# A change to a kernel

A Trainium2 kernel in raw Bass. Each change is traced through the code before it is run; then its result is given, and at the end why.

## The inputs

From the reference program:

~~~python
kernel_name = 'mk_flamingo_gated_d1_seqx_r8_21f7b5'
~~~

The reference program's inputs, by name, type and shape:

~~~text
x: float32 [64, 64, 256]
ctx_2048: float32 [64, 64, 256]
g_xattn: float32 [1]
g_ffn: float32 [1]
L0_xattn_Wq: float32 [256, 256]
L0_xattn_Wk: float32 [256, 256]
L0_xattn_Wv: float32 [256, 256]
L0_ffn_w_gate: float32 [1024, 256]
L0_ffn_w_up: float32 [1024, 256]
L0_ffn_w_down: float32 [256, 1024]
~~~

## The kernel

This version passes the check below.

~~~python
import concourse.bass as bass
from concourse import mybir
from contextlib import ExitStack
F32 = mybir.dt.float32
F32R = mybir.dt.float32r
F16 = mybir.dt.float16
BF16 = mybir.dt.bfloat16
I32 = mybir.dt.int32
ALU = mybir.AluOpType
ACT = mybir.ActivationFunctionType
AX = mybir.AxisListType
BATCH, SEQ, DIM = 64, 64, 256
HEADS, HD = 32, 8
HIDDEN = 1024
P = 128
PAIRS = BATCH * SEQ // P
GROUP = 4
GROUPS = PAIRS // GROUP
KD = DIM // P
CH = HIDDEN // P
GRP_T = 8
ROUNDS = 2
TPR = GRP_T // ROUNDS
VW = 2 * HD
KROW = 4 * HD
LN_EPS, RMS_EPS = 1e-5, 1e-6
RSQRT_BITS = float(0x5F3759DF - (1 << 22))
NEWTON = 3
SCALE = float(HD) ** -0.5
FFN_PIECES = [
    [("D", 0, 0), ("D", 0, 1), ("D", 1, 0), ("D", 1, 1), ("D", 2, 0), ("D", 2, 1)],
    [("D", 3, 0), ("D", 3, 1), ("G", 0), ("U", 0), ("G", 1), ("U", 1)],
    [("G", 2), ("U", 2), ("G", 3), ("U", 3), ("G", 4), ("U", 4)],
    [("G", 5), ("U", 5), ("G", 6), ("U", 6), ("G", 7), ("U", 7)],
]
FIRST_PIECES = [[], [(kind, c) for c in range(3) for kind in "GU"], [(kind, c) for c in range(3, 6) for kind in "GU"],
                [(kind, c) for c in range(6, CH) for kind in "GU"]]
class Step:
    def __init__(self, turn, half, q):
        self.turn, self.half, self.q = turn, half, q
        self.grp = turn * 2 + half
    def back(self, n):
        place = GROUP * self.half + self.q - n
        turns, place = divmod(place, 2 * GROUP)
        return Step(self.turn + turns, place // GROUP, place % GROUP)
    def exists(self):
        return 0 <= GROUP * self.grp + self.q < PAIRS
    def done(self, back=0, per=1):
        return self.grp * (GROUP * per) + per * (self.q - back + 1)
    def part(self, n, per):
        return self.grp * (GROUP * per) + (per * self.q + n)
    def group_count(self, per_group, back, extra=0):
        return self.grp * per_group + (extra - per_group * back)
    def pair(self):
        return GROUP * self.grp + self.q
    def ring(self, n):
        return (GROUP * self.half + self.q) % n
    def pieces(self):
        if self.grp == 1:
            return FIRST_PIECES[self.q] + [None] * (6 - len(FIRST_PIECES[self.q]))
        out = []
        for piece in FFN_PIECES[self.q]:
            back = 2 if piece[0] == "D" else 1
            ok = 0 <= self.grp - back < GROUPS
            out.append(piece if ok else None)
        return out
def slots(emit):
    for i in range(PAIRS + 2 * GROUP):
        group, q = divmod(i, GROUP)
        emit(Step(group // 2, group % 2, q))
def run(work, pair, *more):
    if pair.exists():
        work(pair, *more)
FIRST = Step(0, 0, 0)
def is_first(s):
    return (s.grp, s.q) == (0, 0)
FILL_PAIRS = 7
AHEAD = 2
def filling(s):
    return 0 <= GROUP * s.grp + s.q < FILL_PAIRS
def feeding(s):
    return GROUP * s.grp + s.q >= GROUP + 3
def wait(eng, sem, value):
    if not isinstance(value, int) or value > 0:
        eng.wait_ge(sem, value)
def flamingo_block(nc, x, ctx_in, g_attn, g_ffn, w_qkv, w_up, w_down, out):
    x_t = x.rearrange("(i t b) s d -> i t (b s) d", b=P // SEQ, t=2 * GROUP)
    c_t = ctx_in.rearrange("(i t b) s d -> i t (b s) d", b=P // SEQ, t=2 * GROUP)
    out_g = out.rearrange("(i g t b) s d -> i g (b s) t d", b=P // SEQ, t=GROUP, g=2)
    wqkv_d = w_qkv.rearrange("(k p) n -> p k n", p=P)
    wup_d = w_up.rearrange("(k p) n -> p k n", p=P)
    wdn_d = w_down.rearrange("(k p) n -> p k n", p=P)
    stack = ExitStack()
    with stack:
        def sb(name, shape, dt=F32):
            return stack.enter_context(nc.sbuf_tensor(name, shape, dt))
        def sem(name):
            return stack.enter_context(nc.semaphore(name))
        wqkv_hi, wqkv_lo = (sb(f"wqkv_{n}", [P, KD, 3 * DIM], F32R) for n in ("hi", "lo"))
        wup_hi, wup_lo = (sb(f"wup_{n}", [P, KD, 2 * HIDDEN], F32R) for n in ("hi", "lo"))
        wdn_hi, wdn_lo = (sb(f"wdn_{n}", [P, CH, DIM], F32R) for n in ("hi", "lo"))
        stage = sb("stage", [P, 2, 1024])
        ident32 = sb("ident32", [P, P])
        ident16 = sb("ident16", [P, P], F16)
        neg_half = sb("neg_half", [P, 1])
        one_and_half = sb("one_and_half", [P, 1])
        eps = sb("eps", [P, 1])
        gates = sb("gates", [P, 2])
        tgates = sb("tgates", [P, 2])
        ffn_gate = sb("ffn_gate", [P, 1])
        xbuf = sb("xbuf", [P, 8, DIM])
        cbuf = sb("cbuf", [P, 4, DIM])
        st1, mv1, ve1, rstd1 = sb("st1", [P, 6]), sb("mv1", [P, 2]), sb("ve1", [P, 1]), sb("rstd1", [P, 1])
        st2, mv2, ve2, rstd2 = sb("st2", [P, 6]), sb("mv2", [P, 2]), sb("ve2", [P, 1]), sb("rstd2", [P, 1])
        spare = sb("spare", [P, 2])
        xn = sb("xn", [P, 2, DIM])
        tT_hi, tT_lo = (sb(f"tT_{n}", [P, 2 * KD, P], F32R) for n in ("hi", "lo"))
        sq = sb("sq", [P, 2 * DIM])
        ss, half_ms, rqk, nt = (sb(n, [P, 2 * HEADS]) for n in ("ss", "half_ms", "rqk", "nt"))
        qk32 = sb("qk32", [P, 2 * DIM])
        q4 = sb("q4", [P, HEADS, 4, HD], F16)
        kz_flat = sb("kz", [P, GRP_T * 2 * 2 * 2 * KROW], F16)
        kz = kz_flat[:, :].rearrange("p (g a u z c d) -> p g a u z c d", a=2, u=2, z=2, c=4, d=HD)
        qT = sb("qT", [P, GRP_T, 2, SEQ], F16)
        kT = sb("kT", [P, 2, GRP_T, 2, SEQ], F16)
        vz_flat = sb("vz", [P, 2 * HEADS // 2 * 2 * 2 * VW])
        vz = vz_flat[:, :].rearrange("p (u t b a c) -> p u t b a c", u=2, b=2, a=2, c=VW)
        p32 = sb("p32", [P, ROUNDS, 2, 512])
        oT = sb("oT", [P, 512])
        asum = sb("asum", [P, DIM])
        rinv = sb("rinv", [P, HEADS])
        xr = sb("xr", [P, 8, DIM])
        yn = sb("yn", [P, 2, DIM])
        yT_hi, yT_lo = (sb(f"yT_{n}", [P, 2, KD, 512], F32R) for n in ("hi", "lo"))
        hb = sb("hb", [P, 3, 512])
        h_hi, h_lo = (sb(f"h_{n}", [P, CH, 512], F32R) for n in ("hi", "lo"))
        obuf = sb("obuf", [P, GROUP, DIM])
        bank = [stack.enter_context(nc.psum_tensor(f"bank{i}", [P, 512], F32)) for i in range(8)]
        ffn_ps = bank[0:3]
        tr_ps, qk_ps, o_ps = bank[3:6]
        s_ps = bank[6:8]
        def qk_bank(s):
            return ffn_ps[2] if filling(s) and s.q % 2 else qk_ps
        def v_ps(s):
            return (ffn_ps[0] if filling(s) else tr_ps)[:, 0:DIM]
        y_ps = s_ps[1][:, 0:DIM]
        def kz_rows(low, a):
            return kz[:, :, a, :, a, 2 * low:2 * low + 2, :]
        def k32(a):
            k = qk32[:, DIM:2 * DIM].rearrange("p (g u a d) -> p g u a d", u=2, a=2, d=HD)
            return k[:, :, :, a, :].unsqueeze(3).broadcast_to([P, GRP_T, 2, 2, HD])
        def ffn_bank(piece):
            kind, n = piece[0], piece[1]
            return ffn_ps[(n if kind == "D" else GROUP + 2 * n + (kind == "U")) % 3]
        names = """x_in0 x_in1 x_in2 x_in3 c_in0 c_in1 c_in2 c_in3 w_in0 w_in1 gate_in out_stored
            zeroed kz_zeroed ident_made const_made w_hi w_lo tanh_g gate_half
            bn1 mv1_done ve1_done rstd1_done xn_done tr_done tT_hi_done tT_lo_done qk_done v_done
            sq_done ss_done half_ms_done seeded newton nt1 nt2 nt3 norm_done hi_q hi_k lo_q lo_k qT_done kT_done
            v_taken s_done p_done pv_done oT_done o_done rinv_done attn_done x1_done bn2 mv2_done ve2_done rstd2_done yn_done
            y_tr yT_hi_done yT_lo_done up_done tanh_done gt_done h_done h_hi_done h_lo_done
            down_done out_ready""".split()
        S = {n: sem(n) for n in names}
        x_in = [S[f"x_in{i}"] for i in range(4)]
        c_in = [S[f"c_in{i}"] for i in range(4)]
        w_in = [S[f"w_in{i}"] for i in range(2)]
        pieces = [(wqkv_d[:, k, :], wqkv_hi[:, k, :], wqkv_lo[:, k, :]) for k in range(KD)]
        for k in range(KD):
            for u in range(2):
                c = slice(u * HIDDEN, (u + 1) * HIDDEN)
                pieces.append((wup_d[:, k, c], wup_hi[:, k, c], wup_lo[:, k, c]))
        for u in range(2):
            c = slice(4 * u, 4 * u + 4)
            flat = "p k n -> p (k n)"
            pieces.append((wdn_d[:, c, :], wdn_hi[:, c, :].rearrange(flat), wdn_lo[:, c, :].rearrange(flat)))
        QKV_PIECES, UP_PIECES = KD, 3 * KD
        def staged(i):
            return stage[:, i % 2, 0:pieces[i][1].shape[1]]
        def split_in_slot(s):
            i = QKV_PIECES + s.pair()
            return [i] if i < len(pieces) else []
        block = stack.enter_context(nc.Block())
        @block.sync
        def _(sp):
            def load_weights(i):
                if i >= 2:
                    sp.wait_ge(S["w_lo"], i - 1)
                dst = staged(i)
                if i >= UP_PIECES:
                    dst = dst.rearrange("p (k n) -> p k n", n=DIM)
                sp.dma_start(dst, pieces[i][0]).then_inc(w_in[i % 2], 16)
            def load_pair(s):
                pair = GROUP * s.half + s.q
                wait(sp, S["x1_done"], s.done(8))
                wait(sp, S["tr_done"], s.done(4))
                sp.dma_start(xbuf[:, s.ring(8), :], x_t[s.turn, pair, :, :]).then_inc(x_in[s.q], 16)
                sp.dma_start(cbuf[:, s.q, :], c_t[s.turn, pair, :, :]).then_inc(c_in[s.q], 16)
            def flip_q(s):
                wait(sp, S["s_done"], s.done(1, ROUNDS))
                sp.wait_ge(S["lo_q"], s.done())
                sp.dma_start(qT[:, :, :, :].rearrange("p g b n -> p g (b n)"), q4[:, :, :, :].rearrange("p h c d -> p (h c d)"),
                             transpose=True).then_inc(S["qT_done"], 16)
            def flip_k(s):
                sp.wait_ge(S["lo_k"], s.done())
                for b in range(2):
                    rows = slice(SEQ * b, SEQ * (b + 1))
                    sp.dma_start(kT[:, b, :, :, :].rearrange("p g a m -> p (g a) m"), kz_flat[rows, :],
                                 transpose=True).then_inc(S["kT_done"], 16)
            def emit(s):
                if s.pair() + AHEAD >= GROUP:
                    run(load_pair, s.back(-AHEAD))
                if QKV_PIECES <= s.pair() < len(pieces) - 2:
                    load_weights(s.pair() + 2)
                run(flip_q, s.back(2))
                run(flip_k, s.back(2))
            load_pair(Step(0, 0, 0))
            load_weights(0)
            load_weights(1)
            for q in range(1, GROUP):
                load_pair(Step(0, 0, q))
            for col, g in enumerate((g_attn, g_ffn)):
                sp.dma_start(gates[:, col:col + 1], g.partition_broadcast(P)).then_inc(S["gate_in"], 16)
            load_weights(2)
            load_weights(3)
            for i in range(PAIRS + 2):
                group, q = divmod(i, GROUP)
                emit(Step(group // 2, group % 2, q))
        @block.tensor
        def _(pe):
            mm = nc.tensor.matmul
            def product(o, left, right, first, last):
                (lh, ll), (rh, rl) = left, right
                mm(o, lh, rh, start=first, stop=False)
                mm(o, lh, rl, start=False, stop=False)
                return mm(o, ll, rh, start=False, stop=last)
            def transposes(s):
                pe.wait_ge(c_in[s.q], s.group_count(16, -1))
                if not filling(s.back(1)):
                    wait(pe, S["v_taken"], s.done(1))
                pe.wait_ge(S["xn_done"], s.done())
                for k in range(KD):
                    nc.tensor.transpose(tr_ps[:, k * P:(k + 1) * P], xn[:, s.ring(2), k * P:(k + 1) * P],
                                        ident32[:, :])
                for k in range(KD):
                    last = nc.tensor.transpose(tr_ps[:, (KD + k) * P:(KD + k + 1) * P],
                                               cbuf[:, s.q, k * P:(k + 1) * P], ident32[:, :])
                last.then_inc(S["tr_done"], 1)
            def project(s, part):
                if is_first(s):
                    pe.wait_ge(S["w_lo"], QKV_PIECES)
                pe.wait_ge(S["tT_hi_done"], s.done())
                pe.wait_ge(S["tT_lo_done"], s.done())
                def one(o, source, col):
                    for k in range(KD):
                        last = product(o, (tT_hi[:, KD * source + k, :], tT_lo[:, KD * source + k, :]),
                                       (wqkv_hi[:, k, col:col + DIM], wqkv_lo[:, k, col:col + DIM]),
                                       k == 0, k == KD - 1)
                    return last
                if part == "qk":
                    wait(pe, S["norm_done"], s.done(2 if filling(s) else 1))
                    one(qk_bank(s)[:, 0:DIM], 0, 0)
                    one(qk_bank(s)[:, DIM:2 * DIM], 1, DIM).then_inc(S["qk_done"], 1)
                else:
                    wait(pe, S["v_taken"], s.done(1))
                    one(v_ps(s), 1, 2 * DIM).then_inc(S["v_done"], 1)
            def scores(s, r):
                if r == 0:
                    pe.wait_ge(S["qT_done"], s.done(0, 16))
                    pe.wait_ge(S["kT_done"], s.done(0, 32))
                    wait(pe, S["p_done"], s.done(1, 2 * ROUNDS))
                    wait(pe, S["yT_lo_done"], s.done(2))
                else:
                    pe.wait_ge(S["p_done"], s.part(2, 2 * ROUNDS))
                for tt in range(TPR):
                    g = TPR * r + tt
                    for b in range(2):
                        for u in range(2):
                            rows = slice(SEQ * u, SEQ * (u + 1))
                            o = s_ps[u][:, :].rearrange("p (t b n) -> p t b n", t=TPR, b=2)
                            last = mm(o[:, tt, b, :], kT[rows, b, g, :, :].rearrange("p a m -> p (a m)"), qT[rows, g, b, :], start=True, stop=True)
                last.then_inc(S["s_done"], 1)
            def attend(s, r):
                if r == 0:
                    pe.wait_ge(S["v_taken"], s.done())
                    wait(pe, S["attn_done"], s.done(1))
                pe.wait_ge(S["p_done"], s.part(2 * r + 2, 2 * ROUNDS))
                for k in range(TPR // 2):
                    for b in range(2):
                        for j in range(4):
                            tt, u = 2 * k + j // 2, j % 2
                            t = 2 * (TPR * r + tt) + u
                            col = (TPR // 2 * r + k) * P + b * SEQ
                            last = mm(o_ps[32 * j:32 * j + 32, col:col + SEQ],
                                      vz[:, s.ring(2), t, b, :, :].rearrange("p a c -> p (a c)"),
                                      p32[:, r, u, tt * P + b * SEQ:tt * P + (b + 1) * SEQ], start=True, stop=True)
                last.then_inc(S["pv_done"], 1)
            def out_transposes(s):
                pe.wait_ge(S["oT_done"], s.done())
                for k in range(4):
                    cols = slice(k * P, (k + 1) * P)
                    last = nc.tensor.transpose(o_ps[:, cols], oT[:, cols], ident32[:, :])
                last.then_inc(S["o_done"], 1)
            def y_transposes(s):
                pe.wait_ge(S["yn_done"], s.done())
                pe.wait_ge(S["p_done"], s.done(-1, 2 * ROUNDS) if s.back(-1).exists() else 2 * ROUNDS * PAIRS)
                for k in range(KD):
                    last = nc.tensor.transpose(y_ps[:, k * P:(k + 1) * P], yn[:, s.ring(2), k * P:(k + 1) * P],
                                               ident32[:, :])
                last.then_inc(S["y_tr"], 1)
            def ffn_piece(s, i):
                piece = s.pieces()[i]
                if piece is None:
                    return
                if piece[0] == "D":
                    _, j, part = piece
                    if (j, part) == (0, 0):
                        pe.wait_ge(S["gt_done"], s.group_count(CH, 1))
                        if s.grp == 2:
                            pe.wait_ge(S["w_lo"], len(pieces))
                    if j >= 3 and part == 0:
                        pe.wait_ge(S["out_ready"], s.group_count(GROUP, 2, j - 2))
                    o = ffn_bank(piece)[:, 0:DIM]
                    tok = slice(j * P, (j + 1) * P)
                    for c in range(CH // 2 * part, CH // 2 * (part + 1)):
                        if j == 0:
                            pe.wait_ge(S["h_lo_done"], s.group_count(CH, 2, c + 1))
                        last = product(o, (h_hi[:, c, tok], h_lo[:, c, tok]), (wdn_hi[:, c, :], wdn_lo[:, c, :]),
                                       c == 0, c == CH - 1)
                    if part:
                        last.then_inc(S["down_done"], 1)
                    return
                up, c = piece[0] == "U", piece[1]
                if c == 0 and not up:
                    pe.wait_ge(S["yT_hi_done"], s.group_count(GROUP, 0))
                    pe.wait_ge(S["yT_lo_done"], s.group_count(GROUP, 0))
                    if s.grp == 1:
                        pe.wait_ge(S["w_lo"], UP_PIECES)
                n = 2 * c + up
                if s.grp == 1 and n == 1:
                    pe.wait_ge(S["norm_done"], FILL_PAIRS // 2 * 2)
                if s.grp == 1 and n == 2:
                    pe.wait_ge(S["v_taken"], FILL_PAIRS)
                if n < 3:
                    wait(pe, S["out_ready"], s.group_count(GROUP, 2, n + 2) if s.grp > 1 else 0)
                elif up:
                    pe.wait_ge(S["gt_done"], s.group_count(CH, 1, c))
                else:
                    pe.wait_ge(S["h_done"], s.group_count(CH, 1, c - 1))
                col = slice(up * HIDDEN + c * P, up * HIDDEN + (c + 1) * P)
                half = 1 - s.half
                for k in range(KD):
                    last = product(ffn_bank(piece)[:, :], (wup_hi[:, k, col], wup_lo[:, k, col]),
                                   (yT_hi[:, half, k, :], yT_lo[:, half, k, :]), k == 0, k == KD - 1)
                last.then_inc(S["up_done"], 1)
            pe.wait_ge(S["ident_made"], 2)
            def emit_filling(s):
                run(transposes, s)
                run(attend, s.back(3), 1)
                run(y_transposes, s.back(4))
                run(project, s, "qk")
                run(out_transposes, s.back(3))
                run(scores, s.back(2), 0)
                run(project, s, "v")
                run(scores, s.back(2), 1)
                run(attend, s.back(2), 0)
            def emit(s):
                if filling(s):
                    emit_filling(s)
                    return
                if not filling(s.back(1)):
                    run(project, s.back(1), "qk")
                run(attend, s.back(3), 1)
                run(y_transposes, s.back(4))
                if not filling(s.back(1)):
                    run(project, s.back(1), "v")
                ffn_piece(s.back(2), 0)
                run(out_transposes, s.back(3))
                run(transposes, s)
                run(scores, s.back(2), 0)
                ffn_piece(s.back(2), 1)
                ffn_piece(s.back(2), 2)
                run(scores, s.back(2), 1)
                run(attend, s.back(2), 0)
                ffn_piece(s.back(2), 3)
                ffn_piece(s.back(2), 4)
                ffn_piece(s.back(2), 5)
            slots(emit)
        @block.scalar
        def _(act):
            def split_weights(i):
                act.wait_ge(w_in[i % 2], 16 * (i // 2 + 1))
                nc.scalar.activation(pieces[i][1], staged(i), ACT.Copy).then_inc(S["w_hi"], 1)
            def split_more(s):
                for i in split_in_slot(s):
                    split_weights(i)
            def exps(s, r):
                act.wait_ge(S["s_done"], s.part(r + 1, ROUNDS))
                for u in range(2):
                    nc.scalar.activation(p32[:, r, u, :], s_ps[u][:, :], ACT.Exp, scale=SCALE).then_inc(S["p_done"], 1)
            def t_hi(s):
                act.wait_ge(S["tr_done"], s.done())
                nc.scalar.activation(tT_hi[:, :, :].rearrange("p k n -> p (k n)"), tr_ps[:, :],
                                     ACT.Copy).then_inc(S["tT_hi_done"], 1)
            def take_v(s):
                act.wait_ge(S["v_done"], s.done())
                wait(act, S["pv_done"], s.done(2, ROUNDS))
                for b in range(2):
                    heads = v_ps(s)[SEQ * b:SEQ * (b + 1), :].rearrange("p (t a d) -> p t a d", a=2, d=HD)
                    for a in range(2):
                        last = nc.scalar.activation(vz[SEQ * a:SEQ * (a + 1), s.ring(2), :, b, a, 0:HD], heads[:, :, a, :],
                                                    ACT.Copy)
                last.then_inc(S["v_taken"], 1)
            def squares(s):
                act.wait_ge(S["qk_done"], s.done())
                nc.scalar.activation(sq[:, :], qk_bank(s)[:, :], ACT.Square, scale=float(HD) ** -0.5).then_inc(S["sq_done"], 1)
            def y_hi(s):
                act.wait_ge(S["y_tr"], s.done())
                nc.scalar.activation(yT_hi[:, s.half, :, s.q * P:(s.q + 1) * P],
                                     y_ps.rearrange("p (k n) -> p k n", k=KD),
                                     ACT.Copy).then_inc(S["yT_hi_done"], 1)
            def k_high(s):
                act.wait_ge(S["norm_done"], s.done())
                wait(act, S["kT_done"], s.done(1, 32))
                for a in range(2):
                    last = nc.scalar.activation(kz_rows(0, a), k32(a), ACT.Copy)
                last.then_inc(S["hi_k"], 1)
            def take_oT(s):
                act.wait_ge(S["pv_done"], s.done(0, ROUNDS))
                nc.scalar.activation(oT[:, :], o_ps[:, :], ACT.Copy).then_inc(S["oT_done"], 1)
            def ffn_event(s, i):
                piece = s.pieces()[i]
                if piece is None or piece[0] == "D":
                    return
                c = piece[1]
                if piece[0] == "G":
                    act.wait_ge(S["up_done"], s.group_count(2 * CH, 1, 2 * c + 1))
                    wait(act, S["h_lo_done"], s.group_count(CH, 1, max(c - 2, 0)))
                    nc.scalar.activation(hb[:, c % 3, :], ffn_bank(piece)[:, :], ACT.Tanh,
                                         scale=0.5).then_inc(S["tanh_done"], 1)
                else:
                    act.wait_ge(S["h_done"], s.group_count(CH, 1, c + 1))
                    nc.scalar.activation(h_hi[:, c, :], hb[:, c % 3, :], ACT.Copy).then_inc(S["h_hi_done"], 1)
            def store_out(s):
                if s.grp >= 2:
                    if s.q == 1:
                        last = s.grp - 2 == GROUPS - 1
                        for j in range(GROUP) if last else (None,):
                            rows = slice(0, GROUP) if j is None else slice(j, j + 1)
                            act.wait_ge(S["out_ready"], s.group_count(GROUP, 2, rows.stop))
                            act.dma_start(out_g[s.turn - 1, s.half, :, rows, :],
                                          obuf[:, rows, :]).then_inc(S["out_stored"], 16)
                    elif s.q == 2:
                        act.wait_ge(S["out_stored"], s.group_count(16, 1))
            for i in range(QKV_PIECES):
                split_weights(i)
            def squash_gates():
                act.wait_ge(S["gate_in"], 32)
                nc.scalar.activation(tgates[:, :], gates[:, :], ACT.Tanh).then_inc(S["tanh_g"], 1)
            def emit_filling(s):
                if not is_first(s):
                    run(t_hi, s)
                run(take_oT, s.back(3))
                run(y_hi, s.back(4))
                run(take_v, s.back(1))
                run(squares, s)
                run(k_high, s.back(1))
                run(exps, s.back(2), 0)
                split_more(s)
                run(exps, s.back(2), 1)
            def emit(s):
                if filling(s):
                    emit_filling(s)
                    return
                if not filling(s.back(1)):
                    run(squares, s.back(1))
                run(take_oT, s.back(3))
                run(y_hi, s.back(4))
                run(take_v, s.back(1))
                ffn_event(s.back(2), 0)
                run(t_hi, s)
                run(exps, s.back(2), 0)
                ffn_event(s.back(2), 1)
                run(k_high, s.back(1))
                ffn_event(s.back(2), 2)
                store_out(s.back(2))
                run(exps, s.back(2), 1)
                ffn_event(s.back(2), 4)
                ffn_event(s.back(2), 3)
                ffn_event(s.back(2), 5)
            run(t_hi, FIRST)
            squash_gates()
            act.wait_ge(S["zeroed"], 2)
            act.wait_ge(S["kz_zeroed"], 1)
            slots(emit)
            act.wait_ge(S["out_stored"], 16 * (GROUPS - 1 + GROUP))
        @block.vector
        def _(dve):
            v = nc.vector
            v.memset(one_and_half[:, :], 1.5)
            v.memset(neg_half[:, :], -0.5).then_inc(S["const_made"], 1)
            v.memset(vz_flat[:, :], 0.0).then_inc(S["zeroed"], 1)
            def split_weights(i):
                dve.wait_ge(S["w_hi"], i + 1)
                v.tensor_tensor(pieces[i][2], staged(i), pieces[i][1].bitcast(F32), ALU.subtract).then_inc(S["w_lo"], 1)
            def split_more(s):
                for i in split_in_slot(s):
                    split_weights(i)
            def first_stats(s):
                dve.wait_ge(x_in[s.q], s.group_count(16, -1))
                v.bn_stats(st1[:, :], xbuf[:, s.ring(8), :]).then_inc(S["bn1"], 1)
            def first_mean(s):
                dve.wait_ge(S["bn1"], s.done())
                v.memset(spare[:, 0:1], 0.0)
                v.bn_aggr(mv1[:, :], st1[:, :]).then_inc(S["mv1_done"], 1)
            def first_norm(s):
                dve.wait_ge(S["rstd1_done"], s.done())
                v.tensor_scalar(xn[:, s.ring(2), :], xbuf[:, s.ring(8), :], mv1[:, 0:1], rstd1[:, 0:1],
                                ALU.subtract, ALU.mult).then_inc(S["xn_done"], 1)
            def t_lo(s):
                dve.wait_ge(S["tT_hi_done"], s.done())
                flat = "p k n -> p (k n)"
                v.tensor_tensor(tT_lo[:, :, :].rearrange(flat), tr_ps[:, :],
                                tT_hi[:, :, :].rearrange(flat).bitcast(F32), ALU.subtract).then_inc(S["tT_lo_done"], 1)
            def sums_of_squares(s):
                dve.wait_ge(S["sq_done"], s.done())
                v.tensor_reduce(ss[:, :], sq[:, :].rearrange("p (h d) -> p h d", d=HD), AX.X, ALU.add).then_inc(S["ss_done"], 1)
            def half_means(s):
                dve.wait_ge(S["ss_done"], s.done())
                v.tensor_scalar(half_ms[:, :], ss[:, :], RMS_EPS, 0.5, ALU.add, ALU.mult).then_inc(S["half_ms_done"], 1)
            def guess(s):
                dve.wait_ge(S["half_ms_done"], s.done())
                v.tensor_scalar(rqk[:, :].bitcast(I32), half_ms[:, :].bitcast(I32), -0.5, RSQRT_BITS,
                                ALU.mult, ALU.add).then_inc(S["seeded"], 1)
            def qk_norm(s):
                dve.wait_ge(S["newton"], s.done(0, NEWTON))
                wait(dve, S["lo_k"], s.done(1))
                v.tensor_tensor(qk32[:, :].rearrange("p (h d) -> p h d", d=HD),
                                qk_bank(s)[:, :].rearrange("p (h d) -> p h d", d=HD),
                                rqk[:, :].unsqueeze(2).broadcast_to([P, 2 * HEADS, HD]), ALU.mult).then_inc(S["norm_done"], 1)
            q32 = qk32[:, 0:DIM].rearrange("p (h d) -> p h d", d=HD).unsqueeze(2).broadcast_to([P, HEADS, 2, HD])
            def q_high(s):
                dve.wait_ge(S["norm_done"], s.done())
                wait(dve, S["qT_done"], s.done(1, 16))
                v.tensor_copy(q4[:, :, 0:4:2, :], q32).then_inc(S["hi_q"], 1)
            def q_low(s):
                dve.wait_ge(S["hi_q"], s.done())
                v.tensor_tensor(q4[:, :, 1:4:2, :], q32, q4[:, :, 0:4:2, :], ALU.subtract).then_inc(S["lo_q"], 1)
            def inverses(s):
                dve.wait_ge(S["o_done"], s.done())
                v.reciprocal(rinv[:, :], o_ps[:, :].rearrange("p (h c) -> p h c", c=VW)[:, :, HD]).then_inc(S["rinv_done"], 1)
            def normalize(s):
                dve.wait_ge(S["rinv_done"], s.done())
                v.tensor_tensor(asum[:, :].rearrange("p (h d) -> p h d", d=HD),
                                o_ps[:, :].rearrange("p (h c) -> p h c", c=VW)[:, :, 0:HD],
                                rinv[:, :].unsqueeze(2).broadcast_to([P, HEADS, HD]), ALU.mult).then_inc(S["attn_done"], 1)
            def residual(s):
                dve.wait_ge(S["attn_done"], s.done())
                v.scalar_tensor_tensor(out=xr[:, s.ring(8), :], in0=asum[:, :], scalar=tgates[:, 0:1], in1=xbuf[:, s.ring(8), :],
                                       op0=ALU.mult, op1=ALU.add).then_inc(S["x1_done"], 1)
            def second_stats(s):
                dve.wait_ge(S["x1_done"], s.done())
                v.bn_stats(st2[:, :], xr[:, s.ring(8), :]).then_inc(S["bn2"], 1)
            def second_mean(s):
                dve.wait_ge(S["bn2"], s.done())
                v.memset(spare[:, 1:2], 0.0)
                v.bn_aggr(mv2[:, :], st2[:, :]).then_inc(S["mv2_done"], 1)
            def second_norm(s):
                dve.wait_ge(S["rstd2_done"], s.done())
                v.tensor_scalar(yn[:, s.ring(2), :], xr[:, s.ring(8), :], mv2[:, 0:1], rstd2[:, 0:1],
                                ALU.subtract, ALU.mult).then_inc(S["yn_done"], 1)
            def y_lo(s):
                dve.wait_ge(S["yT_hi_done"], s.done())
                cols = slice(s.q * P, (s.q + 1) * P)
                v.tensor_tensor(yT_lo[:, s.half, :, cols], y_ps.rearrange("p (k n) -> p k n", k=KD),
                                yT_hi[:, s.half, :, cols].bitcast(F32), ALU.subtract).then_inc(S["yT_lo_done"], 1)
            def ffn_event(s, i):
                piece = s.pieces()[i]
                if piece is None:
                    return
                if piece[0] == "D":
                    _, j, part = piece
                    if part:
                        dve.wait_ge(S["down_done"], s.group_count(GROUP, 2, j + 1))
                        pair = GROUP * s.half + j
                        v.scalar_tensor_tensor(out=obuf[:, j, :], in0=ffn_bank(piece)[:, 0:DIM], scalar=ffn_gate[:, 0:1],
                                               in1=xr[:, pair, :], op0=ALU.mult, op1=ALU.add).then_inc(S["out_ready"], 1)
                    return
                c = piece[1]
                buf = hb[:, c % 3, :]
                if piece[0] == "G":
                    dve.wait_ge(S["tanh_done"], s.group_count(CH, 1, c + 1))
                    v.scalar_tensor_tensor(out=buf, in0=buf, scalar=1.0, in1=ffn_bank(piece)[:, :],
                                           op0=ALU.add, op1=ALU.mult).then_inc(S["gt_done"], 1)
                else:
                    dve.wait_ge(S["up_done"], s.group_count(2 * CH, 1, 2 * c + 2))
                    dve.wait_ge(S["gt_done"], s.group_count(CH, 1, c + 1))
                    v.tensor_tensor(buf, buf, ffn_bank(piece)[:, :], ALU.mult).then_inc(S["h_done"], 1)
            def ones_and_zeros():
                dve.wait_ge(S["zeroed"], 1)
                for a in range(2):
                    last = v.memset(vz[SEQ * a:SEQ * (a + 1), :, :, :, a, HD], 1.0)
                last.then_inc(S["zeroed"], 1)
                v.memset(kz_flat[:, :], 0.0).then_inc(S["kz_zeroed"], 1)
            def halve_gate():
                dve.wait_ge(S["tanh_g"], 1)
                v.tensor_scalar(ffn_gate[:, :], tgates[:, 1:2], 0.5, None, ALU.mult).then_inc(S["gate_half"], 1)
                dve.wait_ge(S["gate_half"], 1)
            def emit_filling(s):
                run(first_stats, s.back(-1))
                run(first_mean, s.back(-1))
                run(second_norm, s.back(4))
                if not is_first(s):
                    run(t_lo, s)
                run(y_lo, s.back(4))
                run(first_norm, s.back(-1))
                run(qk_norm, s.back(1))
                run(q_high, s.back(1))
                run(q_low, s.back(1))
                run(inverses, s.back(3))
                run(normalize, s.back(3))
                run(sums_of_squares, s)
                run(half_means, s)
                run(guess, s)
                run(residual, s.back(3))
                run(second_stats, s.back(3))
                run(second_mean, s.back(3))
                split_more(s)
            def emit(s):
                if filling(s):
                    emit_filling(s)
                    return
                if filling(s.back(1)):
                    run(second_norm, s.back(4))
                else:
                    run(first_stats, s)
                    run(first_mean, s)
                    run(sums_of_squares, s.back(1))
                    run(half_means, s.back(1))
                    run(guess, s.back(1))
                    run(first_norm, s)
                run(y_lo, s.back(4))
                ffn_event(s.back(2), 0)
                run(inverses, s.back(3))
                run(normalize, s.back(3))
                run(residual, s.back(3))
                run(t_lo, s)
                ffn_event(s.back(2), 1)
                if not feeding(s):
                    run(second_stats, s.back(3))
                    run(second_mean, s.back(3))
                run(qk_norm, s.back(1))
                run(q_high, s.back(1))
                run(q_low, s.back(1))
                if feeding(s):
                    run(second_stats, s.back(3))
                    run(second_mean, s.back(3))
                ffn_event(s.back(2), 2)
                ffn_event(s.back(2), 3)
                run(second_norm, s.back(3))
                ffn_event(s.back(2), 4)
                ffn_event(s.back(2), 5)
            run(first_stats, FIRST)
            run(first_mean, FIRST)
            run(first_norm, FIRST)
            ones_and_zeros()
            for i in range(QKV_PIECES):
                split_weights(i)
            run(t_lo, FIRST)
            halve_gate()
            slots(emit)
        @block.gpsimd
        def _(pool):
            g = nc.gpsimd
            g.memset(eps[:, :], LN_EPS)
            g.memset(ident32[:, :], 0.0).then_inc(S["const_made"], 1)
            g.memset(ident16[:, :], 0.0).then_inc(S["const_made"], 1)
            pool.wait_ge(S["const_made"], 3)
            for ident in (ident32, ident16):
                g.affine_select(out=ident[:, :], in_=ident[:, :], compare_op=ALU.not_equal, fill=1.0, base=0,
                                pattern=[[-1, P]], channel_multiplier=1).then_inc(S["ident_made"], 1)
            def variance(s, mv, ve, n):
                pool.wait_ge(S["mv" + n + "_done"], s.done())
                g.tensor_tensor(ve[:, :], mv[:, 1:2], eps[:, 0:1], ALU.add).then_inc(S["ve" + n + "_done"], 1)
            def rstd(s, ve, r, n):
                pool.wait_ge(S["ve" + n + "_done"], s.done())
                g.tensor_tensor(r[:, :], ve[:, :], neg_half[:, 0:1], ALU.pow).then_inc(S["rstd" + n + "_done"], 1)
            def newton(s, n):
                if n == 0:
                    pool.wait_ge(S["seeded"], s.done())
                else:
                    pool.wait_ge(S["newton"], s.part(n, NEWTON))
                g.tensor_tensor(nt[:, :], half_ms[:, :], rqk[:, :], ALU.mult).then_inc(S["nt1"], 1)
                pool.wait_ge(S["nt1"], s.part(n + 1, NEWTON))
                g.tensor_tensor(nt[:, :], nt[:, :], rqk[:, :], ALU.mult).then_inc(S["nt2"], 1)
                pool.wait_ge(S["nt2"], s.part(n + 1, NEWTON))
                g.tensor_tensor(nt[:, :], one_and_half[:, 0:1].broadcast_to([P, 2 * HEADS]), nt[:, :],
                                ALU.subtract).then_inc(S["nt3"], 1)
                pool.wait_ge(S["nt3"], s.part(n + 1, NEWTON))
                g.tensor_tensor(rqk[:, :], rqk[:, :], nt[:, :], ALU.mult).then_inc(S["newton"], 1)
            def k_low(s):
                pool.wait_ge(S["hi_k"], s.done())
                for a in range(2):
                    last = g.tensor_tensor(kz_rows(1, a), k32(a), kz_rows(0, a), ALU.subtract)
                last.then_inc(S["lo_k"], 1)
            def h_rest(s, i):
                piece = s.pieces()[i]
                if piece is None or piece[0] != "U":
                    return
                c = piece[1]
                pool.wait_ge(S["h_hi_done"], s.group_count(CH, 1, c + 1))
                g.tensor_tensor(h_lo[:, c, :], hb[:, c % 3, :], h_hi[:, c, :].bitcast(F32), ALU.subtract).then_inc(S["h_lo_done"], 1)
            def emit_filling(s):
                run(newton, s.back(1), 1)
                run(variance, s.back(-1), mv1, ve1, "1")
                run(rstd, s.back(-1), ve1, rstd1, "1")
                run(newton, s.back(1), 2)
                run(k_low, s.back(1))
                run(newton, s, 0)
                run(variance, s.back(3), mv2, ve2, "2")
                run(rstd, s.back(3), ve2, rstd2, "2")
            def emit(s):
                if filling(s):
                    emit_filling(s)
                    return
                if not filling(s.back(1)):
                    run(variance, s, mv1, ve1, "1")
                    run(rstd, s, ve1, rstd1, "1")
                    run(newton, s.back(1), 0)
                run(newton, s.back(1), 1)
                run(newton, s.back(1), 2)
                if feeding(s):
                    run(k_low, s.back(1))
                run(variance, s.back(3), mv2, ve2, "2")
                run(rstd, s.back(3), ve2, rstd2, "2")
                if not feeding(s):
                    run(k_low, s.back(1))
                h_rest(s.back(2), 1)
                h_rest(s.back(2), 3)
                h_rest(s.back(2), 5)
            run(variance, FIRST, mv1, ve1, "1")
            run(rstd, FIRST, ve1, rstd1, "1")
            slots(emit)
def kernel(x, ctx_2048, g_xattn, g_ffn, L0_xattn_Wq, L0_xattn_Wk, L0_xattn_Wv,
           L0_ffn_w_gate, L0_ffn_w_up, L0_ffn_w_down):
    import numpy as np
    import concourse.bacc as bacc
    from concourse.bass_utils import run_bass_kernel_spmd
    kv = np.concatenate([np.asarray(L0_xattn_Wk), np.asarray(L0_xattn_Wv)], axis=0)
    w_qkv = np.concatenate([np.asarray(L0_xattn_Wq), kv[0::2], kv[1::2]], axis=0).T
    w_up = np.concatenate([np.asarray(L0_ffn_w_gate), np.asarray(L0_ffn_w_up)], axis=0).T
    arrays = {
        "x": x, "ctx_in": ctx_2048, "g_attn": g_xattn, "g_ffn": g_ffn,
        "w_qkv": w_qkv, "w_up": w_up, "w_down": np.asarray(L0_ffn_w_down).T,
    }
    nc = bacc.Bacc("TRN2", target_bir_lowering=False, num_devices=1)
    args = []
    for name, a in arrays.items():
        a = arrays[name] = np.ascontiguousarray(a)
        args.append(nc.dram_tensor(name, a.shape, mybir.dt.from_np(a.dtype), kind="ExternalInput").ap())
    args.append(nc.dram_tensor("out", (BATCH, SEQ, DIM), F32, kind="ExternalOutput").ap())
    flamingo_block(nc, *args)
    r = run_bass_kernel_spmd(nc, [arrays], core_ids=[0])
    return r.results[0]["out"]
~~~

## The check

Each version is built for the chip and then run in the instruction-level simulator with its race detector on. The run must end, and the outputs must be finite and agree with the reference within bounds. A version can fail by a data race, a semaphore race, a deadlock, NaN or inf, wrong values, a read of memory that it has not written, or a refusal by the build. The simulator fills memory that was never written with NaN and refuses most reads of bytes that still belong to an earlier tile.

## Change 1, to the kernel above

~~~diff
--- before.py
+++ after.py
@@ -78,6 +78,14 @@
 AHEAD = 2
 def filling(s):
     return 0 <= GROUP * s.grp + s.q < FILL_PAIRS
+def lends_kz(s):
+    return filling(s) and s.q % 2 == 1
+def lends_qkT(s):
+    return filling(s) and s.q % 2 == 1 and s.pair() < FILL_PAIRS - 2
+def kz_before(s):
+    return 2 if filling(s) else 1
+def qkT_before(s):
+    return 1 if s.pair() > FILL_PAIRS - 2 else 2
 def feeding(s):
     return GROUP * s.grp + s.q >= GROUP + 3
 def wait(eng, sem, value):
@@ -119,10 +127,9 @@
         ss, half_ms, rqk, nt = (sb(n, [P, 2 * HEADS]) for n in ("ss", "half_ms", "rqk", "nt"))
         qk32 = sb("qk32", [P, 2 * DIM])
         q4 = sb("q4", [P, HEADS, 4, HD], F16)
-        kz_flat = sb("kz", [P, GRP_T * 2 * 2 * 2 * KROW], F16)
-        kz = kz_flat[:, :].rearrange("p (g a u z c d) -> p g a u z c d", a=2, u=2, z=2, c=4, d=HD)
-        qT = sb("qT", [P, GRP_T, 2, SEQ], F16)
-        kT = sb("kT", [P, 2, GRP_T, 2, SEQ], F16)
+        kz_own = sb("kz", [P, GRP_T * 2 * 2 * 2 * KROW], F16)
+        qT_own = sb("qT", [P, GRP_T * 2 * SEQ], F16)
+        kT_own = sb("kT", [P, 2 * GRP_T * 2 * SEQ], F16)
         vz_flat = sb("vz", [P, 2 * HEADS // 2 * 2 * 2 * VW])
         vz = vz_flat[:, :].rearrange("p (u t b a c) -> p u t b a c", u=2, b=2, a=2, c=VW)
         p32 = sb("p32", [P, ROUNDS, 2, 512])
@@ -135,6 +142,9 @@
         hb = sb("hb", [P, 3, 512])
         h_hi, h_lo = (sb(f"h_{n}", [P, CH, 512], F32R) for n in ("hi", "lo"))
         obuf = sb("obuf", [P, GROUP, DIM])
+        kz_lent = obuf[:, :, :].rearrange("p j n -> p (j n)").bitcast(F16)
+        lent = hb[:, :, :].rearrange("p j n -> p (j n)").bitcast(F16)
+        kT_lent, qT_lent = lent[:, 0:2 * GRP_T * 2 * SEQ], lent[:, 2 * GRP_T * 2 * SEQ:3 * GRP_T * 2 * SEQ]
         bank = [stack.enter_context(nc.psum_tensor(f"bank{i}", [P, 512], F32)) for i in range(8)]
         ffn_ps = bank[0:3]
         tr_ps, qk_ps, o_ps = bank[3:6]
@@ -144,8 +154,15 @@
         def v_ps(s):
             return (ffn_ps[0] if filling(s) else tr_ps)[:, 0:DIM]
         y_ps = s_ps[1][:, 0:DIM]
-        def kz_rows(low, a):
-            return kz[:, :, a, :, a, 2 * low:2 * low + 2, :]
+        def kz_of(s):
+            return kz_lent if lends_kz(s) else kz_own[:, :]
+        def qT_of(s):
+            return qT_lent if lends_qkT(s) else qT_own[:, :]
+        def kT_of(s):
+            return kT_lent if lends_qkT(s) else kT_own[:, :]
+        def kz_rows(s, low, a):
+            rows = kz_of(s).rearrange("p (g a u z c d) -> p g a u z c d", a=2, u=2, z=2, c=4, d=HD)
+            return rows[:, :, a, :, a, 2 * low:2 * low + 2, :]
         def k32(a):
             k = qk32[:, DIM:2 * DIM].rearrange("p (g u a d) -> p g u a d", u=2, a=2, d=HD)
             return k[:, :, :, a, :].unsqueeze(3).broadcast_to([P, GRP_T, 2, 2, HD])
@@ -195,15 +212,16 @@
                 sp.dma_start(xbuf[:, s.ring(8), :], x_t[s.turn, pair, :, :]).then_inc(x_in[s.q], 16)
                 sp.dma_start(cbuf[:, s.q, :], c_t[s.turn, pair, :, :]).then_inc(c_in[s.q], 16)
             def flip_q(s):
-                wait(sp, S["s_done"], s.done(1, ROUNDS))
+                wait(sp, S["s_done"], s.done(qkT_before(s), ROUNDS))
                 sp.wait_ge(S["lo_q"], s.done())
-                sp.dma_start(qT[:, :, :, :].rearrange("p g b n -> p g (b n)"), q4[:, :, :, :].rearrange("p h c d -> p (h c d)"),
+                sp.dma_start(qT_of(s).rearrange("p (g n) -> p g n", g=GRP_T), q4[:, :, :, :].rearrange("p h c d -> p (h c d)"),
                              transpose=True).then_inc(S["qT_done"], 16)
             def flip_k(s):
                 sp.wait_ge(S["lo_k"], s.done())
                 for b in range(2):
                     rows = slice(SEQ * b, SEQ * (b + 1))
-                    sp.dma_start(kT[:, b, :, :, :].rearrange("p g a m -> p (g a) m"), kz_flat[rows, :],
+                    half = kT_of(s).rearrange("p (b r m) -> p b r m", b=2, m=SEQ)[:, b, :, :]
+                    sp.dma_start(half, kz_of(s)[rows, :],
                                  transpose=True).then_inc(S["kT_done"], 16)
             def emit(s):
                 if s.pair() + AHEAD >= GROUP:
@@ -270,13 +288,15 @@
                     wait(pe, S["yT_lo_done"], s.done(2))
                 else:
                     pe.wait_ge(S["p_done"], s.part(2, 2 * ROUNDS))
+                qT = qT_of(s).rearrange("p (g b n) -> p g b n", g=GRP_T, b=2)
+                kT = kT_of(s).rearrange("p (b g n) -> p b g n", b=2, g=GRP_T)
                 for tt in range(TPR):
                     g = TPR * r + tt
                     for b in range(2):
                         for u in range(2):
                             rows = slice(SEQ * u, SEQ * (u + 1))
                             o = s_ps[u][:, :].rearrange("p (t b n) -> p t b n", t=TPR, b=2)
-                            last = mm(o[:, tt, b, :], kT[rows, b, g, :, :].rearrange("p a m -> p (a m)"), qT[rows, g, b, :], start=True, stop=True)
+                            last = mm(o[:, tt, b, :], kT[rows, b, g, :], qT[rows, g, b, :], start=True, stop=True)
                 last.then_inc(S["s_done"], 1)
             def attend(s, r):
                 if r == 0:
@@ -419,9 +439,9 @@
                                      ACT.Copy).then_inc(S["yT_hi_done"], 1)
             def k_high(s):
                 act.wait_ge(S["norm_done"], s.done())
-                wait(act, S["kT_done"], s.done(1, 32))
+                wait(act, S["kT_done"], s.done(kz_before(s), 32))
                 for a in range(2):
-                    last = nc.scalar.activation(kz_rows(0, a), k32(a), ACT.Copy)
+                    last = nc.scalar.activation(kz_rows(s, 0, a), k32(a), ACT.Copy)
                 last.then_inc(S["hi_k"], 1)
             def take_oT(s):
                 act.wait_ge(S["pv_done"], s.done(0, ROUNDS))
@@ -461,10 +481,10 @@
                 run(take_oT, s.back(3))
                 run(y_hi, s.back(4))
                 run(take_v, s.back(1))
+                split_more(s)
                 run(squares, s)
                 run(k_high, s.back(1))
                 run(exps, s.back(2), 0)
-                split_more(s)
                 run(exps, s.back(2), 1)
             def emit(s):
                 if filling(s):
@@ -489,7 +509,7 @@
             run(t_hi, FIRST)
             squash_gates()
             act.wait_ge(S["zeroed"], 2)
-            act.wait_ge(S["kz_zeroed"], 1)
+            act.wait_ge(S["kz_zeroed"], 2)
             slots(emit)
             act.wait_ge(S["out_stored"], 16 * (GROUPS - 1 + GROUP))
         @block.vector
@@ -599,7 +619,8 @@
                 for a in range(2):
                     last = v.memset(vz[SEQ * a:SEQ * (a + 1), :, :, :, a, HD], 1.0)
                 last.then_inc(S["zeroed"], 1)
-                v.memset(kz_flat[:, :], 0.0).then_inc(S["kz_zeroed"], 1)
+                v.memset(kz_own[:, :], 0.0).then_inc(S["kz_zeroed"], 1)
+                v.memset(kz_lent, 0.0).then_inc(S["kz_zeroed"], 1)
             def halve_gate():
                 dve.wait_ge(S["tanh_g"], 1)
                 v.tensor_scalar(ffn_gate[:, :], tgates[:, 1:2], 0.5, None, ALU.mult).then_inc(S["gate_half"], 1)
@@ -615,11 +636,11 @@
                 run(qk_norm, s.back(1))
                 run(q_high, s.back(1))
                 run(q_low, s.back(1))
-                run(inverses, s.back(3))
-                run(normalize, s.back(3))
                 run(sums_of_squares, s)
                 run(half_means, s)
                 run(guess, s)
+                run(inverses, s.back(3))
+                run(normalize, s.back(3))
                 run(residual, s.back(3))
                 run(second_stats, s.back(3))
                 run(second_mean, s.back(3))
@@ -699,7 +720,7 @@
             def k_low(s):
                 pool.wait_ge(S["hi_k"], s.done())
                 for a in range(2):
-                    last = g.tensor_tensor(kz_rows(1, a), k32(a), kz_rows(0, a), ALU.subtract)
+                    last = g.tensor_tensor(kz_rows(s, 1, a), k32(a), kz_rows(s, 0, a), ALU.subtract)
                 last.then_inc(S["lo_k"], 1)
             def h_rest(s, i):
                 piece = s.pieces()[i]
~~~

### Trace

**Step 1. Diff by hunk.**
- New helpers `lends_kz`, `lends_qkT`, `kz_before`, `qkT_before`.
- `kz_own`, `qT_own`, `kT_own` become flat F16 tensors.
- `kz_lent` aliases `obuf`. `kT_lent` and `qT_lent` alias `hb`.
- `kz_of`, `qT_of`, `kT_of` and `kz_rows(s, ...)` pick a buffer per pair.
- `flip_q` and `flip_k` use the picked buffers, and the `s_done` wait uses `qkT_before`.
- `scores` reads the picked qT and kT.
- `k_high` writes the picked kz, with its `kT_done` wait at `kz_before`.
- ACT `split_more` moves ahead of `squares`.
- The ACT `kz_zeroed` wait becomes 2, and DVE zeroes both kz buffers.
- DVE `inverses` and `normalize` move after `guess`.
- `k_low` uses the picked kz.

**Step 2. Alias sizes.** `obuf` holds 4·256 = 1024 fp32 = 2048 F16 per partition. kz needs 8·2·2·2·32 = 2048, an exact fit. `hb` holds 1536 fp32 = 3072 F16. kT takes 0:2048 and qT takes 2048:3072, which also fits. The flat views keep the old order: qT (g, b, n), kT (b, g·a, m). `kT[rows, b, g, :]` has 2·64 = 128 columns, as before. No space is added.

**Step 3. Which pair uses which buffer?** `FILL_PAIRS` = 7, so pairs 0 to 6 fill.
- kz: pairs 1, 3, 5 are lent. Pairs 0, 2, 4, 6 and 7 onward are own.
- qT/kT: `s.pair() < 5` and odd gives pairs 1 and 3 lent. Pairs 0, 2, 4, 5, 6, 7 onward are own.

**Step 4. kz reuse waits.** `k_high(s)` waits on `kT_done` for pair s-2 while filling. Pair 2 waits 32 (pair 0, own), pair 3 waits 64 (pair 1, lent), pair 5 waits for pair 3 and pair 6 for pair 4. Pair 7 is not filling and waits for pair 6. Each count names the previous user of the same buffer. Zero blocks are covered by `act.wait_ge(S["kz_zeroed"], 2)`, and Pool reaches kz only after `hi_k`.

**Step 5. Is each kT/qT reuse guarded?** `flip_q` waits `s.done(qkT_before(s), ROUNDS)`, where `qkT_before` is 1 only if `s.pair() > 5`.
- Pair 2 (own): 2·(2-2+1) = 2, the scores of pair 0, the previous own user.
- Pair 3 (lent): 4, the scores of pair 1.
- Pair 4 (own): 6, the scores of pair 2.
- Pair 5 (own, as `5 < 5` is false): `5 > 5` is also false, so the distance is 2 and the value is 2·(5-2+1) = 8, the scores of pair 3. The previous user of `qT_own` and `kT_own` is pair 4, whose scores end at `s_done` = 10.
- Pair 6 (own): distance 1, value 12, the scores of pair 5.

Pair 5 lacks a direct wait for the reader of pair 4's data.

**Step 6. Does another wait order scores(4) before flip_q(5)?** SP issues `flip_q(5)` in slot 7.
- Before it, `load_pair(9)` waits `x1_done` ≥ 2 and `tr_done` ≥ 6. `load_weights` does not run, since 7 is not below 6. Slot 6 issues `flip_q(4)` and `flip_k(4)`, gated by `lo_q`, `lo_k` and `s_done` ≥ 6.
- `lo_q` ≥ 6 comes from `q_low(5)`, in DVE slot 6. Its predecessors there are `first_stats(7)`, `first_mean(7)`, `second_norm(2)`, `t_lo(6)`, `y_lo(2)`, `first_norm(7)`, `qk_norm(5)` (`newton(5)`, `lo_k(4)`) and `q_high(5)` (`qT_done` of pair 4). None waits for the scores of pair 4. `inverses(3)` now comes later, and it would need only `out_transposes(3)`, which precedes scores(4) on PE.
- `flip_k(5)` waits `lo_k` ≥ 6, through `k_high(5)`: `norm_done(5)` and `kT_done` of pair 3. ACT runs `exps(4, 0)` only after `k_high(5)`.
- On PE slot 6, scores(4) come after `project(6, "qk")`. The QK projection that feeds pair 5 was in slot 5, so it carries no dependence on them.

There is no path from `s_done` = 9 or 10 to the two flips of pair 5. The transposing DMA writes `qT_own`, and `flip_k` writes `kT_own`, while scores(4, 0) or scores(4, 1) may still read them. Scores(4, 1) also waits for `p_done` from `exps(4, 0)`, which widens the window. This is an unordered write after read.

**Step 7. Completion counts on `kT_done`.** Before the change, `k_high(1)` waited for both DMAs of pair 0. Now its value is non-positive, so no wait is emitted. Can `flip_k(1)` be issued while `flip_k(0)` is in flight? `q_high(1)` waits for `qT_done` = 16, not `kT_done`. `lo_k(1)` follows `hi_k(1)`, which is free. So yes, and scores(0) waits `kT_done` ≥ 32 while four DMAs may feed it. The Trainium skill's page "DMA: Bandwidth & Descriptors" says completion is not FIFO per issuing engine, and that two DMAs in flight on one semaphore can meet a wait early. This is a second hazard. Whether it is met depends on how DMA completions on one queue are ordered in the check.

**Step 8. Lent storage against the FFN.** The first `hb` write is `Tanh` in ACT slot 7, after `up_done` ≥ 1. PE issues that product after scores(3) of slot 5, and the Trainium skill's TensorE page says matmuls complete in program order. `obuf` is first written for group 2's "D" work, behind scores(5), which wait for `kT_done` of pair 5. Both loans end in time.

**Step 9. Moved `split_more` on ACT.** In slot 2, ACT waits for piece 4. SP loads it in slot 2 behind `w_lo` ≥ 3, which DVE gives in slot 0. In slot 3, piece 5 needs `w_lo` ≥ 4 from DVE slot 1, and SP first passes the flips of pair 0, whose `lo_k` comes from slot 1. Piece 7 in slot 5 needs the flips of pair 2, whose `lo_k` comes from slot 3 and whose `s_done` wait was met by pair 0. No cycle appears.

**Step 10. Moved `inverses` and `normalize`.** `sums_of_squares(s)` waits on `squares(s)`, which needs `qk_done(s)`. PE issues that before `out_transposes(s-3)`, and its `norm_done` wait is for pair s-2. PE's later `attend(s-2, 0)` waits `attn_done(s-3)`, which DVE still reaches. No deadlock.

**Step 11. Weighing.** The build and first slots look able to proceed. Pair 5 overwrites `qT_own`/`kT_own` with its gate two pairs back although its buffer was used one pair back, so the order is missing on every schedule. The shared `kT_done` count is an earlier but less certain hazard, a semaphore race. Wrong values would be only a consequence of timing. The forecast is a data race between the transposing DMAs of pair 5 and the score matmuls of pair 4.

Verdict before the run: it fails with a data race (chance of passing: 6 in 100).

### Result

The version failed with a semaphore race.

~~~text
SemaphoreRace: SP (I-86) increments semaphore 144:kT_done from 32 to 48 and is not ordered after PE (I-459)'s wait for it >= 32, which can be met by SP (I-76) (incremented it to 16), SP (I-77) (incremented it to 32) and also by SP (I-77) (incremented it to 32) and this update: on hardware the wait may pass after either.
~~~

## Trying a fix

Step 7 found it: pair 1's first key flip raises `kT_done` from 32 to 48, while `scores(0)` waits for pair 0's 32. `flip_k` must wait for its predecessor's full count. Step 5's distance for pair 5 is wrong too; hb's FFN use rules out lending, so its wait changes.

~~~diff
--- before.py
+++ after.py
@@ -86,5 +86,5 @@
     return 2 if filling(s) else 1
 def qkT_before(s):
-    return 1 if s.pair() > FILL_PAIRS - 2 else 2
+    return 1 if s.pair() >= FILL_PAIRS - 2 else 2
 def feeding(s):
     return GROUP * s.grp + s.q >= GROUP + 3
@@ -218,4 +218,5 @@
                              transpose=True).then_inc(S["qT_done"], 16)
             def flip_k(s):
+                wait(sp, S["kT_done"], s.done(1, 32))
                 sp.wait_ge(S["lo_k"], s.done())
                 for b in range(2):
~~~

Each pair's `kT_done` increments now follow the preceding pair's complete count, so none can fill an earlier wait. Pair 5 waits for `s_done` 10 before overwriting pair 4's operands. The risk is a cycle on SP, but `scores(4)` needs only flips issued in slot 6, and the flips awaited on `kT_done` finish without SP. No space is added. A hidden race in the lent buffers remains possible but seems unlikely. Chance of passing: 88 in 100.

The patched version passed the check.

The run confirms the two edits together, though no chip ran them. Neither edit was tested alone, and the data race of pair 5 never showed in a run. "`flip_k` must wait for its predecessor's full count" is too strong, since a separate `kT_done` for even and for odd pairs would also do. The patch cures the fault but gives up any overlap between the key flips of adjacent pairs. No other place needs mending.

## Why change 1 failed

The message and the skill page on DMA give the rule: increments of two DMAs in flight on one semaphore can together meet a wait meant for the first. `k_high` of pair 1 used to hold the next flips back. A chip could read a kT half that has not landed, so the harm is real. For pair 5 the rule is that an overwrite waits for the buffer's last reader, not for a fixed distance.

The trace in hindsight. Step 7 found this fault, but step 11 ranked it as "less certain", because step 7 left open "how DMA completions on one queue are ordered in the check". The page it cited already denies FIFO completion, and the missing wait at pair 1 holds on every schedule. It also arises several pairs before pair 5, so the semaphore race should have led.

Step 4 slips too in "Each count names the previous user of the same buffer". It took a count for an identity. The wait of 128 in `k_high` of pair 5 could be filled partly by the flips of pair 4. The earlier `exps` of pair 3 on ACT do not help, because the scores behind them rest on the same ambiguous count.

The second fault, in steps 5 and 6, recounts correctly: pair 5 waited for 8 while pair 4's scores end at 10, and no other wait orders them. The failing run stopped on the semaphore, so this race was not shown. In the patched version `s.pair() >= FILL_PAIRS - 2` gives distance 1 and the value 10.

To carry over. When a buffer is doubled and its reuse wait moves one pair further back, check whether that wait also kept two pairs' DMAs from being in flight on one semaphore; if it did, a wait on the shared count can be ambiguous wherever no other wait keeps the next pair's DMAs back.
